# A change to a kernel

A Trainium2 kernel in raw Bass. Each change is traced through the code before it is run; then its result is given, and at the end why.

## The inputs

From the reference program:

~~~python
kernel_name = 'mk_seq_preln_d4_jaxref_r8_fb8ea1'
~~~

The reference program's inputs, by name, type and shape:

~~~text
L0_attn_x: float32 [4, 1024, 128]
L0_attn_W_Q: float32 [128, 128]
L0_attn_W_K: float32 [128, 128]
L0_attn_W_V: float32 [128, 128]
L0_attn_W_O: float32 [128, 128]
L0_ffn_w_gate: float32 [128, 8]
L0_ffn_w_expert: float32 [128, 128]
L0_ffn_b_expert: float32 [128]
L1_attn_qkv_w: float32 [3072, 128]
L1_attn_z_w: float32 [1024, 128]
L1_attn_b_w: float32 [8, 128]
L1_attn_a_w: float32 [8, 128]
L1_attn_conv_w: float32 [3072, 1, 4]
L1_attn_dt_bias: float32 [8]
L1_attn_A_log: float32 [8]
L1_attn_norm_w: float32 [128]
L1_attn_out_w: float32 [128, 1024]
L1_ffn_Wqkv: float32 [6, 128, 3072]
L1_ffn_q_scale: float32 [6, 64]
L1_ffn_k_scale: float32 [6, 64]
L1_ffn_Wo: float32 [6, 1024, 128]
L1_ffn_ln_g: float32 [6, 128]
L1_ffn_ln_b: float32 [6, 128]
L1_ffn_W1: float32 [6, 128, 682]
L1_ffn_b1: float32 [6, 682]
L1_ffn_W2: float32 [6, 341, 128]
L1_ffn_b2: float32 [6, 128]
L2_ffn_gate_w: float32 [8, 128]
L2_ffn_w1: float32 [8, 256, 128]
L2_ffn_w2: float32 [8, 128, 256]
L2_ffn_w3: float32 [8, 256, 128]
L3_attn_Wq: float32 [128, 128]
L3_attn_Wk: float32 [128, 128]
L3_attn_Wv: float32 [128, 128]
L3_attn_Wb: float32 [128, 4]
L3_attn_conv_q_w: float32 [128, 4]
L3_attn_conv_k_w: float32 [128, 4]
L3_attn_conv_v_w: float32 [128, 4]
L3_attn_local_w: float32 [128, 7]
L3_attn_mid_w: float32 [128, 25]
L3_attn_r_w1: float32 [184, 368]
L3_attn_r_b1: float32 [368]
L3_attn_r_w2: float32 [368, 16]
L3_attn_r_b2: float32 [16]
L3_attn_mix_w: float32 [4, 32]
L3_attn_onorm_w: float32 [32]
L3_attn_Wo: float32 [128, 128]
L3_ffn_router_w: float32 [8, 128]
L3_ffn_router_b: float32 [8]
L3_ffn_expert_w: float32 [8, 128, 128]
L3_ffn_expert_b: float32 [8, 128]
~~~

## The kernel

This version passes the check below. Parts that the changes do not touch are left out, as marked.

~~~python
from contextlib import ExitStack
import numpy as np
import concourse.bass as bass
from concourse import mybir
F32 = mybir.dt.float32
U32 = mybir.dt.uint32
ACT = mybir.ActivationFunctionType
ALU = mybir.AluOpType
AX = mybir.AxisListType
ds = bass.ds
P = 128
BATCH = 4
BLOCKS = 8
TILES = BATCH * BLOCKS
# ... lines 15 to 18 left out
class Stage:
# ... lines 20 to 26 left out
    def sb(self, name, shape, dt=F32):
        return self.ctx.enter_context(self.nc.sbuf_tensor(f"{self.name}_{name}", shape, dt))
    def ps(self, name, shape=(P, 512)):
        return self.ctx.enter_context(self.nc.psum_tensor(f"{self.name}_{name}", list(shape), F32))
    def sems(self, names):
        made = {n: self.ctx.enter_context(self.nc.semaphore(f"{self.name}_{n}")) for n in names.split()}
        nums = sorted(sem.num for sem in made.values())
        starts = [n for n in nums if n - 1 not in nums]
        ends = [n + 1 for n in nums if n + 1 not in nums]
        self.ranges = [range(a, b) for a, b in zip(starts, ends)]
        return made
# ... lines 38 to 49 left out
        self.engine, self.sem, self.n = engine, sem, 0
# ... lines 51 to 54 left out
def tile(X, i):
    return X[:, ds(i, 1), :].rearrange("p a d -> p (a d)")
# ... lines 57 to 178 left out
        self.slot, self.ring = {}, {}
# ... lines 180 to 212 left out
        self.slot[key] = len(self.slot_a)
# ... lines 214 to 256 left out
                    v.tensor_scalar(WT[:, 0, :], WT[:, 0, :], HD0 ** -0.5, None, ALU.mult).then_inc(s["zeroed"], 1)
# ... lines 258 to 261 left out
                    v.tensor_copy(Ktok[:, :, :, SLOPE_ROW], slopes[:]).then_inc(s["zeroed"], 1)
# ... lines 263 to 266 left out
def causal_heads(nc, st, X, XNT, c, WT, WOT, Qtok, Ktok, Vaug, pv):
# ... lines 268 to 288 left out
    with nc.Block(no_gpsimd_drain=True) as block:
        @block.tensor
        def _(pe):
# ... lines 292 to 307 left out
            def project(b, n):
# ... lines 309 to 331 left out
            def score(n, r, half):
# ... lines 333 to 429 left out
        def _(a):
# ... lines 431 to 444 left out
            def exps(n, r):
# ... lines 446 to 449 left out
                for half in range(2):
                    for j in WEIGH_HEADS[half]:
                        key = ("weigh", n, r, j)
                        a.wait_ge(s["ring_full"], plan.ring[key] + 1)
                        a.activation(E[:, m % 3, j, 0:w], ring_of(key)[:, 0:w], ACT.Exp).then_inc(s["ring_a"], 1)
            def take_sums(n, k):
                a.wait_ge(s["weighed"], n * ROUNDS0 + CHUNK_END[k] + 1)
                a.activation(sums[:, k, :], pv[:], ACT.Copy).then_inc(s["sums_out"], 1)
            def keep_ring(key, to):
                a.wait_ge(s["ring_full"], plan.ring[key] + 1)
                a.activation(to, ring_of(key), ACT.Copy).then_inc(s["ring_a"], 1)
# ... lines 461 to 500 left out
        def _(v):
            count = {"masked": 0, "rsum": 0}
            def split(b, n):
                key = ("qkv", b, n)
                v.wait_ge(s["slot_full"], plan.slot[key] + 1)
# ... lines 506 to 509 left out
            def row_max(n, r, half):
                key = ("score", n, r, half)
                v.wait_ge(s["slot_full"], plan.slot[key] + 1)
# ... lines 513 to 527 left out
            def join_max(n):
                v.wait_ge(s["slot_v"], plan.slot_read_v(("score", n, ROUNDS0 - 1, 1)))
# ... lines 530 to 570 left out
def l0_ffn_stage(nc, X, XNT, c, w_gate, w_expert, b_expert):
    BANKS = 4
    with Stage(nc, "f0") as st:
# ... lines 574 to 579 left out
        at = st.sb("at", [P, TILES, 8], U32)
# ... lines 581 to 586 left out
        s = st.sems("loaded logits_ready y_ready chosen shifted exps place_ready y_used chain")
        with nc.Block(no_gpsimd_drain=True) as block:
# ... lines 589 to 595 left out
            def _(a):
                a.wait_ge(s["shifted"], 1)
                a.activation(ex[:], ex[:], ACT.Exp).then_inc(s["exps"], 1)
# ... lines 599 to 662 left out
TAPS = 4
RMS_EPS = 1e-6
LEVELS = [1, 2, 4, 8, 16, 32, 64]
def l1_gates_stage(nc, XNT, c, a_b_wT, rows, g_all, beta_all):
    H = HEADS1
    with Stage(nc, "g1") as st:
# ... lines 669 to 672 left out
        s = st.sems("rows_ps ab_ps row_kept rate_ready lin_ready th_ready mag_ready soft_ready done chain act_chain")
        full = [P, TILES, H]
        with nc.Block(no_gpsimd_drain=True) as block:
# ... lines 676 to 682 left out
            def _(a):
                step = Chain(a, s["act_chain"])
                a.wait_ge(s["row_kept"], 1)
                a.activation(bc[:, :, H:], bc[:, :, H:], ACT.Exp).then_inc(s["rate_ready"], 1)
                a.wait_ge(s["lin_ready"], 1)
                a.activation(th[:], ab[:, :, H:], ACT.Tanh, scale=0.5).then_inc(s["th_ready"], 1)
# ... lines 689 to 692 left out
            def _(v):
# ... lines 694 to 698 left out
                v.tensor_tensor(lin[:], ab[:, :, 0:H], bc[:, :, 0:H].broadcast_to(full), ALU.add).then_inc(s["lin_ready"], 1)
# ... lines 700 to 709 left out
                v.tensor_tensor(g_all[:], relu[:], bc[:, :, H:].broadcast_to(full), ALU.mult).then_inc(s["done"], 1)
                v.wait_ge(s["done"], 1)
        st.end_step()
def l1_attention_stage(nc, X, XNT, c, d):
    H = HEADS1
    xnt4 = XNT[:].rearrange("p (b s) -> p b s", b=BATCH)
    with Stage(nc, "a1") as outer:
# ... lines 717 to 723 left out
        with Stage(nc, "a1c") as st:
            s = st.sems("loaded done")
            with nc.Block(no_gpsimd_drain=True) as block:
                @block.sync
                def _(sp):
                    sp.dma_start(rows[:, 0:H], d["L1_attn_dt_bias"].rearrange("(a d) -> a d", a=1)).then_inc(s["loaded"], 16)
                    sp.dma_start(rows[:, H:2 * H], d["L1_attn_A_log"].rearrange("(a d) -> a d", a=1)).then_inc(s["loaded"], 16)
# ... lines 731 to 734 left out
                def _(v):
                    v.wait_ge(s["loaded"], 64)
                    v.tensor_scalar(half_norm[:, 1:2], half_norm[:, 0:1], 0.5, None, ALU.mult).then_inc(s["done"], 1)
                    v.wait_ge(s["done"], 1)
# ... lines 739 to 743 left out
        S = outer.sb("S", [P, G, P])
# ... lines 745 to 751 left out
        with Stage(nc, "a1z") as st:
            s = st.sems("zeroed sums_ps decays_ready")
            sums = st.ps("sums", (P, 3, 4 * P))
            with nc.Block(no_gpsimd_drain=True) as block:
# ... lines 756 to 761 left out
                def _(a):
                    a.wait_ge(s["sums_ps"], 1)
                    a.activation(decays[:].rearrange("p n t h -> p n (t h)"), sums[:, :, 0:TILES * H],
                                 ACT.Exp).then_inc(s["decays_ready"], 1)
                    a.wait_ge(s["decays_ready"], 1)
                @block.vector
                def _(v):
# ... lines 769 to 773 left out
                    v.memset(eps[:], RMS_EPS).then_inc(s["zeroed"], 1)
                    v.wait_ge(s["zeroed"], 1)
# ... lines 776 to 779 left out
SMALL = 5
# ... lines 781 to 783 left out
def delta_chunk_steps(nc, st, X, xnt4, c, d, w, raw_w, taps, half_norm, S, hist, g_all, beta_all, nb_all, XT, T64, xs, eps,
# ... lines 785 to 788 left out
    ga, E, sb, Eincl, Estrict = (st.sb(n, four) for n in ("ga", "E", "sb", "Eincl", "Estrict"))
# ... lines 790 to 794 left out
    bank = [st.ps(f"bank{n}", (P, G, P)) for n in range(8)]
    s = st.sems("xs_ready raw_ps raw_copied conv_ready hist_kept ga_ready dt_ps E_ready sb_ready "
# ... lines 797 to 800 left out
    K, T0 = 0, TAPS - 1
# ... lines 802 to 814 left out
    with nc.Block(no_gpsimd_drain=True) as block:
# ... lines 816 to 830 left out
        def _(pe):
            def turn_weights(n, part):
# ... lines 833 to 838 left out
                else:
                    pe.wait_ge(s["w_ready"], 2 * n + 1)
                    pe.wait_ge(s["scaled"], n + 1)
# ... lines 842 to 1022 left out
        def _(a):
            def keep_weights(n, part):
# ... lines 1025 to 1027 left out
                if part == 0:
# ... lines 1029 to 1034 left out
                    last.then_inc(s["scaled"], 1)
                a.wait_ge(s["w_ps"], 2 * n + 1 + part)
                if part == 0:
# ... lines 1038 to 1040 left out
                    a.activation(into[:, OUT_W, :], bank[2][:, 3, :], ACT.Copy, scale=half_norm[:, 1:2]).then_inc(s["w_ready"], 1)
                else:
                    a.activation(into[:, V_W:V_W + TAPS, :], bank[2][:], ACT.Copy).then_inc(s["w_ready"], 1)
            keep_weights(0, 0)
            keep_weights(0, 1)
            for step in range(steps):
                j, q, r, e = phases(step)
                def evict_z(n):
# ... lines 1049 to 1053 left out
                    if n < 6:
                        a.activation(Zt[:], bank[1][:, :, 0:32], ACT.Copy).then_inc(s["zt_ready"], 1)
                    else:
                        a.activation(Zt6[64:P], bank[1][64:P, :, 0:64], ACT.Copy).then_inc(s["zt_ready"], 1)
                def keep_raw(n, at):
# ... lines 1059 to 1063 left out
                    a.activation(hist[:, n, :, T0:], bank[at][:], ACT.Copy).then_inc(s["raw_copied"], 1)
# ... lines 1065 to 1071 left out
                if e is not None:
# ... lines 1073 to 1075 left out
                    a.activation(yT[:], bank[7][:], ACT.Copy).then_inc(s["yT_ready"], 1)
                if q is not None:
                    a.wait_ge(s["ktok_ps"], q + 1)
                    a.activation(ktok[:, q % 2], bank[3][:], ACT.Copy).then_inc(s["ktok_ready"], 1)
# ... lines 1080 to 1093 left out
                if j is not None:
# ... lines 1095 to 1098 left out
                    a.activation(E[:], bank[7][:], ACT.Exp).then_inc(s["E_ready"], 1)
                if q is not None:
                    a.wait_ge(s["vtok_ps"], q + 1)
                    a.activation(vtok[:, q % 2], bank[3][:], ACT.Copy).then_inc(s["vtok_ready"], 1)
                if q is not None:
# ... lines 1104 to 1107 left out
                    a.activation(T64[quarter(1), :, 32:64], T[quarter(1)], ACT.Copy).then_inc(s["T64a_ready"], 1)
                evict_z(5)
                if q is not None:
                    a.wait_ge(s["t_ps"], q + 1)
                    a.activation(T64[quarter(1), :, 0:32], bank[2][quarter(1), :, 0:32], ACT.Copy).then_inc(s["T64b_ready"], 1)
# ... lines 1113 to 1165 left out
        def _(v):
            chain = Chain(v, s["chain"])
            ident = small[:, SMALL:SMALL + 1, :].broadcast_to(tiny)
            for step in range(steps):
                j, q, r, e = phases(step)
                slot = None if q is None else q % 2
# ... lines 1172 to 1216 left out
                if q is not None:
                    v.wait_ge(s["lev0_ready"], q + 1)
                    v.tensor_tensor(XTc[:], lev[:, 0], ident, ALU.add).then_inc(s["X_ready"], 1)
# ... lines 1220 to 1261 left out
                if q is not None:
# ... lines 1263 to 1268 left out
                    v.tensor_tensor(AT[:, slot], bank[0][:], Eincl[:], ALU.mult).then_inc(s["AT_ready"], 1)
                if q is not None:
# ... lines 1271 to 1274 left out
                    v.tensor_copy(XT[0:64, slot, :, 64:P], bank[4][0:64, :, 0:64]).then_inc(s["x6_ready"], 1)
# ... lines 1276 to 1281 left out
DEPTH = 6
HEADSW = 16
HDW = 64
INNER = HEADSW * HDW
WINDOW = 32
KEYS = WINDOW + P
HALFW = P // 2
# ... lines 1289 to 1294 left out
def scale_rotation(g, scaled, rope, qks):
    for n in range(2):
        last = g.tensor_tensor(scaled[:, 2 * n], rope[:, 2 * n], qks[:, n:n + 1, :].broadcast_to([P, BLOCKS + 1, HDW]), ALU.mult)
        for k in range(2):
            o, p = k * 32, 32 - k * 32
            last = g.tensor_tensor(scaled[:, 2 * n + 1, :, o:o + 32], rope[:, 2 * n + 1, :, o:o + 32],
                                   qks[:, n:n + 1, p:p + 32].broadcast_to([P, BLOCKS + 1, 32]), ALU.mult)
    return last
def l1_ffn_stage(nc, X, padded, XNT, c, d):
    Y = padded[:, 1:TILES + 1, :]
    with Stage(nc, "w") as outer:
        rope = outer.sb("rope", [P, 4, BLOCKS + 1, HDW])
        scaled = outer.sb("scaled", [P, 4, BLOCKS + 1, HDW])
        band = outer.sb("band", [P, BLOCKS, 2 * WINDOW])
        shifts = outer.sb("shifts", [P, 2, P])
        has_prev = outer.sb("has_prev", [P, 2, BLOCKS + 2])
        wqkv = outer.sb("wqkv", [P, 3 * INNER])
        wo = outer.sb("wo", [P, INNER // P, P])
# ... lines 1313 to 1316 left out
        with Stage(nc, "wc") as st:
            s = st.sems("loaded")
            with nc.Block(no_gpsimd_drain=True) as block:
                @block.sync
                def _(sp):
                    sp.dma_start(rope[:], d["const_rope"]).then_inc(s["loaded"], 16)
                    sp.dma_start(band[:], d["const_band"]).then_inc(s["loaded"], 16)
                    sp.dma_start(shifts[:], d["const_shifts"]).then_inc(s["loaded"], 16)
                    sp.dma_start(has_prev[:], d["const_has_prev"]).then_inc(s["loaded"], 16)
# ... lines 1326 to 1328 left out
        def attention_loads(l):
            qkv = d["L1_ffn_Wqkv"][ds(l, 1)].rearrange("a p n -> (a p) n")
            loads = [(qks[:, 0, :], d["L1_ffn_q_scale"][ds(l, 1), :].broadcast_to([P, HDW])),
                     (qks[:, 1, :], d["L1_ffn_k_scale"][ds(l, 1), :].broadcast_to([P, HDW])),
                     (wqkv[:, 0:2 * INNER], qkv[:, 0:2 * INNER]),
                     (wo[:], d["L1_ffn_Wo"][ds(l, 1)].rearrange("a (k p) n -> (a p) k n", p=P))]
            for k in range(2):
                at = 2 * INNER + k * INNER // 2
                loads.append((wqkv[:, at:at + INNER // 2].rearrange("p (a d) -> p a d", d=HDW),
                              qkv[:, 2 * INNER:3 * INNER].rearrange("p (a k d) -> p a k d", k=2, d=HDW)[:, :, k, :]))
            return loads
        def unit_loads(l):
            loads = [(w1[:], d["L1_ffn_W1"][ds(l, 1)].rearrange("a p n -> (a p) n")),
                     (w2[UNITS - 2 * P:UNITS - 2 * P + 1, 2, :], d["L1_ffn_b2"][ds(l, 1), :]),
                     (gb[:, 0:1], d["L1_ffn_ln_g"][ds(l, 1), :].rearrange("a p -> p a")),
                     (gb[:, 1:2], d["L1_ffn_ln_b"][ds(l, 1), :].rearrange("a p -> p a"))]
            for n, (k0, k1) in enumerate(PIECES):
                loads.append((w2[0:k1 - k0, n, :], d["L1_ffn_W2"][ds(l, 1), k0:k1, :].rearrange("a p n -> (a p) n")))
                for half in range(2):
                    loads.append((b1[0:k1 - k0, half, n:n + 1],
                                  d["L1_ffn_b1"][ds(l, 1), half * UNITS + k0:half * UNITS + k1].rearrange("a p -> p a")))
            return loads
        with Stage(nc, "wl") as st:
            s = st.sems("loaded scaled_ready")
            with nc.Block(no_gpsimd_drain=True) as block:
                @block.sync
                def _(sp):
                    loads = attention_loads(0)
                    for dst, src in loads:
                        sp.dma_start(dst, src).then_inc(s["loaded"], 16)
                    sp.wait_ge(s["loaded"], 16 * len(loads))
                @block.gpsimd
                def _(g):
                    g.wait_ge(s["loaded"], 16 * len(attention_loads(0)))
                    scale_rotation(g, scaled, rope, qks).then_inc(s["scaled_ready"], 1)
                    g.wait_ge(s["scaled_ready"], 1)
# ... lines 1365 to 1375 stand in the diff
            s = st.sems("added")
            with nc.Block(no_gpsimd_drain=True) as block:
                @block.vector
                def _(v):
# ... lines 1380 to 1391 stand in the diff
    rot, part = (XNT[:, n * 2 * INNER:(n + 1) * 2 * INNER].rearrange("p (n h d) -> p n h d", n=2, d=HDW)
                 for n in range(2))
    norm = st.sb("norm", [P, 2, H])
    rnorm = st.sb("rnorm", [P, 2, H])
    least, primed = st.sb("least", [P, H]), st.sb("primed", [P, 2])
    qT = st.sb("qT", [P, 2, A, P])
    kT = st.sb("kT", [P, 2, A, KEYS])
    sc = st.sb("sc", [P, H, LOOK])
    smax, total, rtotal = (st.sb(n, [P, H]) for n in ("smax", "total", "rtotal"))
    pc = st.sb("pc", [P, H, LOOK])
    pT = st.sb("pT", [P, A, P])
    o = st.sb("o", [P, H, HDW])
    oT = st.sb("oT", [P, INNER // P, P])
# ... lines 1405 to 1411 stand in the diff
    Q, K = 0, 1
    bank = {Q: 0, K: 2}
    def two_banks(ps, k):
# ... lines 1415 to 1423 stand in the diff
                         (ATTEND, "probs_ready total_in total_ready pT_ps pT_ready o_ps o_ready oT_ps oT_ready out_ps added")):
        for name in names.split():
# ... lines 1426 to 1432 stand in the diff
        def before(engine, name, each=1):
            if count(name, k - 1) > 0:
                engine.wait_ge(s[name], each * count(name, k - 1))
        @block.sync
        def _(sp):
            if project is not None:
                now(sp, "v_ready")
                if attend is not None:
                    now(sp, "o_ps")
                for p in range(2):
                    cols = slice(p * A * HDW, (p + 1) * A * HDW)
                    at = p * LOOK
                    sp.dma_start(v_look[at:at + WINDOW, w, 0, :], v_all[P - WINDOW:P, u, cols]).then_inc(s["v_moved"], 16)
                    sp.dma_start(v_look[at + WINDOW:at + LOOK, w, 0, :], v_all[0:WINDOW, w, cols]).then_inc(s["v_moved"], 16)
                    for n in range(1, W):
                        sp.dma_start(v_look[at:at + LOOK, w, n, :], v_all[(n - 1) * WINDOW:(n + 1) * WINDOW, w, cols]
                                     ).then_inc(s["v_moved"], 16)
# ... lines 1450 to 1459 stand in the diff
                g.tensor_tensor(kT[:, w, :, 0:WINDOW], kT[:, u, :, P:KEYS],
                                has_prev[:, 1, ds(project % BLOCKS, 1)].unsqueeze(2).broadcast_to([P, A, WINDOW]),
                                ALU.mult).then_inc(s["kT_kept"], 1)
            if project is not None:
                for n, (part_in, summed, rnorm_in, done) in enumerate((("k_part", "k_sum", "k_rnorm", "k_rot"),
                                                                       ("q_part", "q_sum", "q_rnorm", "q_rot"))):
                    at = 1 - n
                    now(g, part_in)
                    g.tensor_tensor(rot[:, at], rot[:, at], part[:, at], ALU.add).then_inc(s[summed], 1)
                    now(g, rnorm_in, 2)
                    now(g, summed)
                    g.tensor_tensor(rot[:, at], rot[:, at], spread(rnorm[:, at, :], HDW), ALU.mult).then_inc(s[done], 1)
            if score is not None:
                now(g, "max_ready")
                g.tensor_tensor(sc[:], sc[:], spread(smax[:], LOOK), ALU.subtract).then_inc(s["less_max"], 1)
# ... lines 1475 to 1482 stand in the diff
        @block.scalar
        def _(a):
            def square(n, ready, done):
                now(a, ready)
                a.activation(sq[:, n].rearrange("p h d -> p (h d)"), two_banks(front, bank[n]),
                             ACT.Square).then_inc(s[done], 1)
            def root(n, ready, done):
                now(a, ready)
                a.activation(norm[:, n, :], norm[:, n, :], ACT.Sqrt).then_inc(s[done], 1)
            if attend is not None:
                before(a, "less_max")
                before(a, "pT_ps")
                before(a, "total_in")
                a.activation(flat(pc[:]), flat(sc[:]), ACT.Exp, scale=QK_SCALE).then_inc(s["probs_ready"], 1)
            if project is not None:
                a.activation(primed[:, 1:2], primed[:, 0:1], ACT.Sqrt)
                root(K, "k_norm_in", "k_root")
                before(a, "q_norm_in")
                square(Q, "q_ps", "sq_q")
            if attend is not None:
# ... lines 1503 to 1518 stand in the diff
                             ACT.Copy).then_inc(s["kT_ready"], 1)
# ... lines 1520 to 1525 stand in the diff
                square(K, "k_ps", "sq_k")
            if project is not None:
                now(a, "qT_ps")
                a.activation(qT[:, w], front[:, bank[Q]:bank[Q] + 2, :].rearrange("p k (h n) -> p (k h) n", n=P),
# ... lines 1530 to 1538 stand in the diff
                for i in range(A):
                    last = pe.transpose(front[:, first + i // 4, (i % 4) * P:(i % 4 + 1) * P],
# ... lines 1541 to 1548 stand in the diff
                for i in range(A):
                    last = pe.transpose(back[:, i // 4, (i % 4) * P:(i % 4 + 1) * P],
                                        pc[:, 2 * i:2 * i + 2, :].rearrange("p h x -> p (h x)"), c.ident)
                last.then_inc(s["pT_ps"], 1)
            if score is not None:
                before(pe, "qT_ready")
                before(pe, "kT_ready")
                before(pe, "kT_kept")
                before(pe, "sc_ready")
                for i in range(A):
                    for n in range(W):
                        for p in range(2):
                            r = slice(p * HDW, (p + 1) * HDW)
                            last = pe.matmul(scored[n * WINDOW:(n + 1) * WINDOW, p, i * LOOK:(i + 1) * LOOK],
# ... lines 1563 to 1585 stand in the diff
                        for p in range(2):
                            r = slice(p * LOOK, (p + 1) * LOOK)
                            last = pe.matmul(back[n * WINDOW:(n + 1) * WINDOW, p, i * HDW:(i + 1) * HDW],
                                             pT[r, i, n * WINDOW:(n + 1) * WINDOW],
                                             v_look[r, w, n, i * HDW:(i + 1) * HDW], start=True, stop=True)
                last.then_inc(s["o_ps"], 1)
            if project is not None:
                now(pe, "k_rot")
                now(pe, "v_ready")
                turn(K, bank[K], "kT_ps")
            if attend is not None:
                now(pe, "o_ready")
                for i in range(INNER // P):
# ... lines 1599 to 1612 stand in the diff
                for i in range(INNER // P):
                    last = pe.matmul(back[:, 0, 0:P], oT[:, i, :], wo[:, i, :], start=(i == 0), stop=(i == INNER // P - 1))
                last.then_inc(s["out_ps"], 1)
        @block.vector
        def _(v):
            def rotate(n, ready, turned, done):
                src = front[:, bank[n]:bank[n] + 2, :].rearrange("p k (h d) -> p (k h) d", d=HDW)
                cos = scaled[:, 2 * n, ds(project % BLOCKS, 1), :].broadcast_to([P, H, HDW])
                sin = scaled[:, 2 * n + 1, ds(project % BLOCKS, 1), :]
                if n == Q:
                    now(v, ready)
                else:
                    before(v, ready)
                before(v, turned)
                v.tensor_tensor(rot[:, n], src, cos, ALU.mult)
                for i in range(2):
                    p0, p1 = i * 32, 32 - i * 32
                    last = v.tensor_tensor(part[:, n, :, p0:p0 + 32], src[:, :, p1:p1 + 32],
                                           sin[:, :, p0:p0 + 32].broadcast_to([P, H, 32]), ALU.mult)
                last.then_inc(s[done], 1)
            def invert(n, root_in, done):
                now(v, root_in)
# ... lines 1635 to 1641 stand in the diff
                mine = Y[:, ds(n + 1, 1), :].rearrange("p a d -> p (a d)")
# ... lines 1643 to 1653 stand in the diff
                now(v, "total_in")
# ... lines 1655 to 1670 stand in the diff
                    now(v, "probs_ready")
                v.tensor_tensor(by_parity(sc[:]), scored[:].rearrange("p k (a x) -> p k a x", x=LOOK),
                                band[:, ds(score % BLOCKS, 1), :].unsqueeze(1).broadcast_to([P, 2, A, LOOK]),
                                ALU.add).then_inc(s["sc_ready"], 1)
                now(v, "sc_ready")
                v.tensor_reduce(smax[:], sc[:], AX.X, ALU.max).then_inc(s["max_ready"], 1)
            if attend == TILES - 1:
                add_out(attend)
                v.wait_ge(s["added"], TILES)
    with nc.Block(no_gpsimd_drain=True) as block:
        @block.sync
        def _(sp):
            for dst, src in loads:
                sp.dma_start(dst, src).then_inc(s["units_loaded"], 16)
# ... lines 1685 to 1691 stand in the diff
            v.memset(least[:], 1e-12)
            v.memset(Y[:, 0:1, :], 0.0)
            v.memset(Y[:, TILES + 1:TILES + 3, :], 0.0)
            v.memset(primed[:], 0.0).then_inc(s["pads_zeroed"], 1)
            v.wait_ge(s["pads_zeroed"], 1)
# ... lines 1697 to 1709 stand in the diff
            sp.wait_ge(s["units_loaded"], 16 * len(loads))
    st.end_step()
def geglu_steps(nc, st, Y, c, shifts, w1, w2, b1, gb, loads, scaled, rope, qks):
    GROUPS = TILES // G
    PER_BATCH = BLOCKS // G
    stats, mv = st.sb("stats", [P, G, 6]), st.sb("mv", [P, G, 2])
    var, std, rstd = (st.sb(n, [P, G]) for n in ("var", "std", "rstd"))
    xn = st.sb("xn", [P, G, P])
    xnT = st.sb("xnT", [P, 2, G * P])
    gate, hid = st.sb("gate", [P, 3, G * P]), st.sb("hid", [P, 2, 3, G * P])
    xf, xnp = st.ps("xf", (P, G, P)), st.ps("xnp", (P, G * P))
    ap_, gp = st.ps("ap", (P, 2, 512)), st.ps("gp", (P, 2, 512))
    outp = st.ps("outp", (P, 2, G, P))
    s = st.sems("ones_set shifted stats_done aggr_done var_ready std_ready rstd_done xn_ready xn_ps xnT_ready a_ps g_ps "
                "gate_ready hid_ready out_ps added "
                "next_loaded next_scaled")
    with nc.Block(no_gpsimd_drain=True) as block:
        @block.sync
        def _(sp):
            for dst, src in loads:
                sp.dma_start(dst, src).then_inc(s["next_loaded"], 16)
            if loads:
                sp.wait_ge(s["next_loaded"], 16 * len(loads))
# ... lines 1733 to 1735 left out
        def _(g):
            g.memset(hid[:, :, 2, :], 1.0).then_inc(s["ones_set"], 1)
            g.wait_ge(s["ones_set"], 1)
            if loads:
                g.wait_ge(s["next_loaded"], 16 * len(loads))
                scale_rotation(g, scaled, rope, qks).then_inc(s["next_scaled"], 1)
                g.wait_ge(s["next_scaled"], 1)
        @block.scalar
        def _(a):
            def root(i):
                a.wait_ge(s["var_ready"], i + 1)
                a.activation(std[:], var[:], ACT.Sqrt).then_inc(s["std_ready"], 1)
# ... lines 1748 to 1758 left out
            root(0)
            keep_turned(0)
            for i in range(GROUPS):
                if i + 1 < GROUPS:
                    root(i + 1)
# ... lines 1764 to 1828 left out
        def _(v):
# ... lines 1830 to 1862 left out
            def accumulate(i):
                v.wait_ge(s["out_ps"], i + 1)
                v.tensor_tensor(Y[:, tiles_of(i), :], outp[:, i % 2], Y[:, tiles_of(i), :], ALU.add).then_inc(s["added"], 1)
# ... lines 1866 to 1881 left out
def l2_attention_stage(nc, X, XN, XNT, c):
    with Stage(nc, "a2") as st:
# ... lines 1884 to 1895 left out
        s = st.sems("xs_ready xv_ready norm2_ready norm_ready diag_ready row_ready rrow_done dots_ready sim_ready "
                    "exps out_ready out_used added ones_set chain")
        with nc.Fori(0, BATCH) as b:
            with nc.Block(no_gpsimd_drain=True) as block:
                @block.scalar
                def _(a):
                    a.activation(xs[:], XNT[:, ds(b * SEQ, SEQ)], ACT.Copy).then_inc(s["xs_ready"], 1)
# ... lines 1903 to 1905 left out
                    a.activation(rrow[:], wide[:, 0, :], ACT.Copy).then_inc(s["rrow_done"], 1)
                    for t in range(BLOCKS):
                        a.wait_ge(s["sim_ready"], t + 1)
                        a.activation(E[:, t, :], sim[:, t % 2, :], ACT.Exp).then_inc(s["exps"], 1)
                @block.gpsimd
                def _(g):
                    g.memset(xv[:, :, P:P + 1], 1.0)
                    g.tensor_copy(xv[:, :, 0:P], XN[:, ds(b * BLOCKS, BLOCKS), :]).then_inc(s["xv_ready"], 1)
# ... lines 1914 to 1971 left out
def l2_ffn_stage(nc, X, XNT, c, gate_w, w1, w2, w3):
    with Stage(nc, "f2") as outer:
# ... lines 1974 to 1984 left out
        with Stage(nc, "f2s") as st:
            full = [P, TILES, EXPERTS]
            NG = TILES // G
            lg, size, gap, first, second, rest = (st.sb(n, full) for n in ("lg", "size", "gap", "first", "second", "rest"))
# ... lines 1989 to 1991 left out
            at = st.sb("at", [P, TILES, 8], U32)
# ... lines 1993 to 2001 left out
            s = st.sems("logits_ready shifted1 exps h1_ready h3_ready th_ready act_ready y_ready y_used chain")
            work = [(g, e) for g in range(NG) for e in range(EXPERTS)]
            with nc.Block(no_gpsimd_drain=True) as block:
                @block.scalar
                def _(a):
                    a.wait_ge(s["shifted1"], 1)
                    a.activation(ex1[:], ex1[:], ACT.Exp)
                    a.activation(ex2[:], ex2[:], ACT.Exp).then_inc(s["exps"], 1)
# ... lines 2010 to 2113 left out
PATHS = 4
PAIRS = [(0, 1), (0, 2), (0, 3), (1, 2), (1, 3), (2, 3)]
FEATS = HEADS3 * (2 * PATHS + len(PAIRS))
# ... lines 2117 to 2129 left out
def l3_paths_stage(nc, outer, XN, XNT, c, d, outs):
# ... lines 2131 to 2140 left out
    with Stage(nc, "a3w") as st:
        s = st.sems("loaded scaled")
        with nc.Block(no_gpsimd_drain=True) as block:
            @block.sync
            def _(sp):
                loads = [(proj[:, n, :], d[f"L3_attn_W{w}"]) for n, w in enumerate("qkv")]
# ... lines 2147 to 2151 left out
                sp.wait_ge(s["loaded"], 16 * len(loads))
            @block.vector
            def _(v):
# ... lines 2155 to 2158 left out
                v.tensor_scalar(taps[:], taps[:], 0.5, None, ALU.mult).then_inc(s["scaled"], 1)
                v.wait_ge(s["scaled"], 1)
# ... lines 2161 to 2171 left out
def l3_paths_steps(nc, st, XNT, c, b, proj, wb, taps, wide_taps, raw, act, qk, vh, lm, bp, nbp, rnq, k_tok, outs):
# ... lines 2173 to 2175 left out
    root = st.sb("root", [P, CHUNKS3])
    tb = st.sb("tb", [P, CHUNKS3])
    s = st.sems("raw_ready raw_copied conv_ready th_ready silu_ready sq_ready small_ps tanh_ready sums_ready "
# ... lines 2179 to 2183 left out
    with nc.Block(no_gpsimd_drain=True) as block:
# ... lines 2185 to 2231 left out
        def _(a):
            for n in range(3):
                a.wait_ge(s["raw_ready"], n + 1)
                a.activation(raw[:, n, TAPS - 1:], rawp[:, n, :], ACT.Copy).then_inc(s["raw_copied"], 1)
# ... lines 2236 to 2244 left out
            a.activation(k_tok[:, :, b, :], rawp[:, 0].rearrange("p (n e) -> p n e", e=CHUNK3),
                         ACT.Copy).then_inc(s["ktok_kept"], 1)
# ... lines 2247 to 2249 left out
            a.activation(root[:], ss[:], ACT.Sqrt).then_inc(s["roots_ready"], 1)
# ... lines 2251 to 2253 left out
            a.activation(outs[:, mine, 3, :], by_tile(rawp[:, 1]), ACT.Copy).then_inc(s["path_kept"], 1)
            a.wait_ge(s["path_ps"], 2)
            a.activation(outs[:, mine, 0, :], by_tile(rawp[:, 2]), ACT.Copy).then_inc(s["path_kept"], 1)
            a.wait_ge(s["path_ps"], 3)
            a.activation(outs[:, mine, 1, :], by_tile(mid[:]), ACT.Copy).then_inc(s["path_kept"], 1)
# ... lines 2259 to 2305 left out
def l3_chunk_steps(nc, st, c, small, within, qk, bp, nbp, rnq, k_tok, outs):
    H = HEADS3
# ... lines 2308 to 2310 left out
    sb, N, T, Zt = (st.sb(n, tiny) for n in ("sb", "N", "T", "Zt"))
    lev = st.sb("lev", [P, SMALL] + tiny[1:])
    AT, XT = (st.sb(n, [P, 2] + tiny[1:]) for n in ("AT", "XT"))
    S, R, u = (st.sb(n, [P, BATCH, 32]) for n in ("S", "R", "u"))
# ... lines 2315 to 2318 left out
    s = st.sems("gq_ps sb_ready N_ready lev_ready zt_ps zt_ready T_ready x_ps X_ready AT_ready k_ps R_ready u_ps u_ready s_ps "
# ... lines 2320 to 2324 left out
    with nc.Block(no_gpsimd_drain=True) as block:
        @block.tensor
        def _(pe):
# ... lines 2328 to 2337 left out
            for step in range(steps):
# ... lines 2339 to 2359 left out
                def look(n):
# ... lines 2361 to 2365 left out
                    each(ms, per_batch(kps), chan(1, r), per_batch(S)).then_inc(s["k_ps"], 1)
# ... lines 2367 to 2405 left out
        def _(a):
            for step in range(steps):
                q, r = phases(step)
                if q is not None:
                    for n in range(1, SMALL):
# ... lines 2411 to 2413 left out
                        a.activation(Zt[:], ztp[:], ACT.Copy).then_inc(s["zt_ready"], 1)
                if r is not None:
# ... lines 2416 to 2418 left out
                    a.activation(oT[:].rearrange("p b (n e) -> p n b e", n=PER), ops[:].rearrange("p (n b) e -> p n b e", n=PER),
                                 ACT.Copy).then_inc(s["o_kept"], 1)
# ... lines 2421 to 2436 left out
        def _(v):
            ident = small[:, SMALL:SMALL + 1, :].broadcast_to(tiny)
# ... lines 2439 to 2441 left out
            for step in range(steps):
# ... lines 2443 to 2448 left out
                def subtract(n):
# ... lines 2450 to 2452 left out
                    v.wait_ge(s["k_ps"], k + 1)
# ... lines 2454 to 2484 left out
                if q is not None:
                    v.wait_ge(s["lev_ready"], SMALL * q + 1)
                    v.tensor_tensor(XT[:, q % 2], lev[:, 0], ident, ALU.add).then_inc(s["X_ready"], 1)
# ... lines 2488 to 2499 left out
                if r is not None:
                    v.wait_ge(s["turned"], r + 1)
                    v.tensor_tensor(by_batch[:, :, r, 2, :].rearrange("p b (h d) -> p b h d", h=H),
                                    ztp[:].rearrange("p (b a) e -> p b a e", b=BATCH),
                                    rnq[:, :, r, :].unsqueeze(3).broadcast_to([P, BATCH, H, HD3]), ALU.mult).then_inc(s["o_ready"], 1)
            v.wait_ge(s["o_ready"], BLOCKS)
    st.end_step()
def l3_router_stage(nc, outer, X, XNT, c, d, outs):
    HC = [(0, P), (P, 2 * P), (2 * P, HIDDEN3 + 1)]
    Q = HEADS3 * PATHS
# ... lines 2510 to 2514 left out
    wo = outer.sb("wo", [P, P])
# ... lines 2516 to 2520 left out
    with Stage(nc, "a3v") as st:
        pr = st.ps("pr", (P, P))
        s = st.sems("loaded row_ps done")
        with nc.Block(no_gpsimd_drain=True) as block:
            @block.sync
            def _(sp):
                loads = [(rw1a[:], d["L3_attn_r_w1"][0:P, :]), (rw1b[0:FEATS, :], d["L3_attn_r_w1"][P:P + FEATS, :]),
# ... lines 2528 to 2543 left out
            def _(v):
# ... lines 2545 to 2552 left out
                last.then_inc(s["done"], 1)
                v.wait_ge(s["done"], 1)
        st.end_step()
    with Stage(nc, "a3s") as st:
        sq4 = st.sb("sq4", [P, G, PATHS, P])
        prod = st.sb("prod", [P, G, NP, P])
        mean, square, dev = (st.sb(n, [P, G, PATHS, HEADS3]) for n in ("mean", "square", "dev"))
# ... lines 2560 to 2574 left out
        s = st.sems("sq4_ready sums_ready F_ready FT_ps FT_ready h1_ready th_ready hid_ready hT_ps hT_ready lg_ready shifted "
# ... lines 2576 to 2579 left out
        with nc.Block(no_gpsimd_drain=True) as block:
            @block.tensor
            def _(pe):
# ... lines 2583 to 2596 left out
                def project(g):
# ... lines 2598 to 2677 left out
            def _(v):
# ... lines 2679 to 2684 left out
                def crosses(g, x):
                    first, count = [(0, 3), (3, 2), (5, 1)][x]
# ... lines 2687 to 2811 left out
            at = st.sb("at", [P, TILES, 8], U32)
# ... lines 2813 to 2913 left out
def build(nc, d, out, stages):
    with ExitStack() as ctx:
        def sb(name, shape):
            return ctx.enter_context(nc.sbuf_tensor(name, shape, F32))
# ... lines 2918 to 2921 left out
        for k, stage in enumerate(SUBLAYERS):
            if k in stages:
                with ExitStack() as inner:
                    padded = inner.enter_context(nc.sbuf_tensor(f"XN{k}", [P, TILES + 3, P], F32))
                    XN = padded[:, 1:TILES + 1, :]
# ... lines 2927 to 2955 left out
def more_constants():
# ... lines 2957 to 2971 left out
    has_prev = np.ones((P, 2, BLOCKS + 2))
# ... lines 2973 to 2976 left out
    first = (np.arange(BLOCKS)[None, :] * P + np.arange(P)[:, None] // WINDOW * WINDOW - WINDOW)[:, :, None]
# ... lines 2978 to 3018 left out
~~~

## The check

Each version is built for the chip and then run in the instruction-level simulator with its race detector on. The run must end, and the outputs must be finite and agree with the reference within bounds. A version can fail by a data race, a semaphore race, a deadlock, NaN or inf, wrong values, a read of memory that it has not written, or a refusal by the build. The simulator fills memory that was never written with NaN and refuses most reads of bytes that still belong to an earlier tile. The race detector takes semaphore waits and drains, with what follows from them, as order. Queue order serves between TensorE's matmuls and transposes, except in the row-tile case below; on another engine it does not order a compute instruction's write after an earlier compute instruction's read, whatever the distance. It also counts as data races, when nothing orders them, two engines on one PSUM bank and 32-partition quadrant, reads included; two matmuls from different row tiles of one tiling mode into one bank and quadrant; and two Pool instructions in which different Q7 cores both read or both write the same 16 partitions, the cores being counted from each operand's start partition. A wait on an engine's compute instruction covers its earlier compute instructions. Most reads of SBUF or PSUM bytes last written under another tensor's name are refused, padding included.

## Change 1, to the kernel above

~~~diff
--- before.py
+++ after.py
@@ -1365,11 +1365,11 @@
             st.end_step()
         with nc.Fori(0, DEPTH - 1) as l:
             with Stage(nc, "wa") as st:
-                window_attention_steps(nc, st, padded, XNT, c, scaled, band, has_prev, shifts, wqkv, wo, unit_loads(l))
+                window_attention_steps(nc, st, padded, XNT, c, scaled, band, has_prev, wqkv, wo, unit_loads(l))
             with Stage(nc, "wf") as st:
                 geglu_steps(nc, st, Y, c, shifts, w1, w2, b1, gb, attention_loads(l + 1), scaled, rope, qks)
         with Stage(nc, "wal") as st:
-            window_attention_steps(nc, st, padded, XNT, c, scaled, band, has_prev, shifts, wqkv, wo, unit_loads(DEPTH - 1))
+            window_attention_steps(nc, st, padded, XNT, c, scaled, band, has_prev, wqkv, wo, unit_loads(DEPTH - 1))
         with Stage(nc, "wfl") as st:
             geglu_steps(nc, st, Y, c, shifts, w1, w2, b1, gb, [], scaled, rope, qks)
         with Stage(nc, "wx") as st:
@@ -1380,12 +1380,11 @@
                     v.tensor_tensor(X[:], X[:], Y, ALU.add).then_inc(s["added"], 1)
                     v.wait_ge(s["added"], 1)
             st.end_step()
-def window_attention_steps(nc, st, Y, XNT, c, scaled, band, has_prev, shifts, wqkv, wo, loads):
+def window_attention_steps(nc, st, Y, XNT, c, scaled, band, has_prev, wqkv, wo, loads):
     H, A, W = HEADSW, HEADSW // 2, P // WINDOW
     LOOK = 2 * WINDOW
     MOVES = 2 * (W + 1)
-    y = st.sb("y", [P, 2, P])
-    xsT = st.sb("xsT", [P, 2, P])
+    xT = st.sb("xT", [P, 2, BLOCKS * P + 1])
     v_all = st.sb("v_all", [P, 2, INNER])
     v_look = st.sb("v_look", [P, 2, W, A * HDW])
     sq = st.sb("sq", [P, 2, H, HDW])
@@ -1405,7 +1404,7 @@
     front = st.ps("front", (P, 4, 512))
     scored = st.ps("scored", (P, 2, 512))
     back = st.ps("back", (P, 2, 512))
-    s = st.sems("y_copied xsT_ps xsT_ready q_ps k_ps v_ps v_ready v_moved sq_q sq_k k_norm_in q_norm_in k_root q_root k_rnorm q_rnorm "
+    s = st.sems("xT_ps xT_ready q_ps k_ps v_ps v_ready v_moved sq_q sq_k k_norm_in q_norm_in k_root q_root k_rnorm q_rnorm "
                 "q_part k_part q_sum q_rot k_sum k_rot qT_ps kT_ps qT_ready kT_ready kT_kept scores_ps "
                 "sc_ready max_ready less_max probs_ready total_in total_ready pT_ps pT_ready o_ps o_ready "
                 "oT_ps oT_ready out_ps added zeroed pads_zeroed units_loaded")
@@ -1415,9 +1414,10 @@
         return ps[:, k:k + 2, :].rearrange("p k n -> p (k n)")
     def by_parity(x):
         return x.rearrange("p (a k) x -> p k a x", k=2)
-    TURN, PROJECT, SCORE, ATTEND = range(4)
+    FETCH, TURN, PROJECT, SCORE, ATTEND = range(-1, 4)
     begins = {}
-    for stage, names in ((TURN, "y_copied xsT_ps xsT_ready k_ps sq_k"),
+    for stage, names in ((FETCH, "xT_ps xT_ready"),
+                         (TURN, "k_ps sq_k"),
                          (PROJECT, "q_ps v_ps v_ready v_moved sq_q k_norm_in q_norm_in k_root q_root k_rnorm q_rnorm q_part k_part "
                                    "q_sum q_rot k_sum k_rot qT_ps kT_ps qT_ready kT_ready"),
                          (SCORE, "kT_kept scores_ps sc_ready max_ready less_max"),
@@ -1426,7 +1426,9 @@
             begins[name] = stage
     def count(name, step):
         return min(step - begins[name] + 1, TILES)
-    def pipeline_step(block, k, turn_in=None, project=None, score=None, attend=None):
+    def x_of(n):
+        return xT[:, n // BLOCKS % 2, n % BLOCKS * P:(n % BLOCKS + 1) * P]
+    def pipeline_step(block, k, fetch=None, turn_in=None, project=None, score=None, attend=None):
         u, w = k % 2, (k + 1) % 2
         def now(engine, name, each=1):
             engine.wait_ge(s[name], each * count(name, k))
@@ -1450,10 +1452,6 @@
                 now(sp, "v_moved", 16 * MOVES)
         @block.gpsimd
         def _(g):
-            if turn_in is not None:
-                before(g, "xsT_ps")
-                g.tensor_copy(y[:, u], Y[:, ds(turn_in + 1, 1), :].rearrange("p a d -> p (a d)")
-                              ).then_inc(s["y_copied"], 1)
             if score is not None and project is not None:
                 before(g, "kT_ready")
                 before(g, "scores_ps")
@@ -1475,8 +1473,6 @@
                 if project is not None:
                     now(g, "kT_kept")
                 now(g, "less_max")
-            if turn_in is not None:
-                now(g, "y_copied")
             if project is not None:
                 now(g, "k_rot")
                 now(g, "q_rot")
@@ -1503,16 +1499,12 @@
                 now(a, "pT_ps")
                 before(a, "o_ps")
                 a.activation(flat(pT[:]), two_banks(back, 0), ACT.Copy).then_inc(s["pT_ready"], 1)
-            if turn_in is not None:
-                now(a, "xsT_ps")
-                before(a, "v_ps")
-                a.activation(xsT[:, u, :], back[:, 1, 0:P], ACT.Copy).then_inc(s["xsT_ready"], 1)
             if project is not None:
+                root(Q, "q_norm_in", "q_root")
+                a.activation(primed[:, 1:2], primed[:, 0:1], ACT.Exp)
                 now(a, "v_ps")
                 before(a, "v_moved", 16 * MOVES)
                 a.activation(v_all[:, w, :], two_banks(front, bank[K]), ACT.Copy).then_inc(s["v_ready"], 1)
-                root(Q, "q_norm_in", "q_root")
-                a.activation(primed[:, 1:2], primed[:, 0:1], ACT.Exp)
                 now(a, "kT_ps")
                 a.activation(kT[:, w, :, WINDOW:KEYS],
                              front[:, bank[K]:bank[K] + 2, :].rearrange("p k (h n) -> p (k h) n", n=P),
@@ -1520,6 +1512,12 @@
             if attend is not None:
                 now(a, "oT_ps")
                 a.activation(flat(oT[:]), two_banks(back, 0), ACT.Copy).then_inc(s["oT_ready"], 1)
+            if fetch is not None:
+                buf, at = fetch // BLOCKS % 2, fetch % BLOCKS * P
+                now(a, "xT_ps")
+                a.activation(xT[0:HALFW, buf, at:at + P], front[0:HALFW, bank[Q], 0:P], ACT.Copy)
+                a.activation(xT[HALFW:P, buf, at + 1:at + 1 + P], front[HALFW:P, bank[Q], 0:P],
+                             ACT.Copy).then_inc(s["xT_ready"], 1)
             if turn_in is not None:
                 if project is not None:
                     now(a, "k_norm_in")
@@ -1530,9 +1528,9 @@
                              ACT.Copy).then_inc(s["qT_ready"], 1)
         @block.tensor
         def _(pe):
-            def product(n, first, done, slot):
+            def product(n, first, done, which):
                 for i in range(2):
-                    last = pe.matmul(front[:, first + i, :], xsT[:, slot, :], wqkv[:, (2 * n + i) * 512:(2 * n + i + 1) * 512],
+                    last = pe.matmul(front[:, first + i, :], x_of(which), wqkv[:, (2 * n + i) * 512:(2 * n + i + 1) * 512],
                                      start=True, stop=True)
                 last.then_inc(s[done], 1)
             def turn(n, first, done):
@@ -1541,8 +1539,10 @@
                                         rot[:, n, 2 * i:2 * i + 2, :].rearrange("p h d -> p (h d)"), c.ident)
                 last.then_inc(s[done], 1)
             if project is not None:
+                if project == 0:
+                    before(pe, "xT_ready")
                 before(pe, "qT_ready")
-                product(Q, bank[Q], "q_ps", w)
+                product(Q, bank[Q], "q_ps", project)
             if attend is not None:
                 now(pe, "probs_ready")
                 before(pe, "added")
@@ -1563,23 +1563,12 @@
                                              qT[r, u, i, n * WINDOW:(n + 1) * WINDOW],
                                              kT[r, u, i, n * WINDOW:n * WINDOW + LOOK], start=True, stop=True)
                 last.then_inc(s["scores_ps"], 1)
-            if turn_in is not None:
-                x = back[:, 1, 0:P]
-                now(pe, "y_copied")
-                if attend is not None:
-                    now(pe, "pT_ready")
-                pe.matmul(x[0:HALFW], y[:, u, 0:HALFW], c.ident, start=True, stop=True)
-                pe.matmul(x[HALFW:P], y[:, u, HALFW:P], shifts[:, 0, :], start=True, stop=False)
-                pe.matmul(x[HALFW:P, 0:1], y[:, w, HALFW:P], has_prev[:, 0, ds(turn_in % BLOCKS, 1)], start=False,
-                          stop=True).then_inc(s["xsT_ps"], 1)
             if project is not None:
                 before(pe, "sq_k")
                 now(pe, "k_part")
-                product(2, bank[K], "v_ps", w)
+                product(2, bank[K], "v_ps", project)
             if attend is not None:
                 now(pe, "pT_ready")
-                if turn_in is not None:
-                    now(pe, "xsT_ready")
                 pe.wait_ge(s["v_moved"], 16 * MOVES * (attend + 1))
                 for i in range(A):
                     for n in range(W):
@@ -1599,14 +1588,23 @@
                     last = pe.transpose(back[:, i // 4, (i % 4) * P:(i % 4 + 1) * P],
                                         o[:, 2 * i:2 * i + 2, :].rearrange("p h d -> p (h d)"), c.ident)
                 last.then_inc(s["oT_ps"], 1)
+            if fetch is not None:
+                if project is not None:
+                    now(pe, "q_part")
+                    now(pe, "sq_q")
+                else:
+                    before(pe, "xT_ready")
+                pe.transpose(front[:, bank[Q], 0:P], tile(Y, fetch + 1), c.ident).then_inc(s["xT_ps"], 1)
             if turn_in is not None:
-                now(pe, "xsT_ready")
+                before(pe, "xT_ready")
                 if project is not None:
                     now(pe, "kT_ready")
-                product(K, bank[K], "k_ps", u)
+                product(K, bank[K], "k_ps", turn_in)
             if project is not None:
                 now(pe, "q_rot")
                 now(pe, "sq_q")
+                if fetch is not None:
+                    now(pe, "xT_ready")
                 turn(Q, bank[Q], "qT_ps")
             if attend is not None:
                 now(pe, "oT_ready")
@@ -1635,7 +1633,11 @@
                 v.tensor_tensor(norm[:, n, :], norm[:, n, :], least[:], ALU.max).then_inc(s[done], 1)
                 v.wait_ge(s[done], 2 * project + 1)
                 v.reciprocal(rnorm[:, n, :], norm[:, n, :]).then_inc(s[done], 1)
-            def square_sums(n, norm_in, used):
+            def square_sums(n, squared, norm_in, used):
+                if n == Q:
+                    now(v, squared)
+                else:
+                    before(v, squared)
                 before(v, used, 2)
                 v.tensor_reduce(norm[:, n, :], sq[:, n], AX.X, ALU.add).then_inc(s[norm_in], 1)
             def add_out(n):
@@ -1643,11 +1645,11 @@
                 v.wait_ge(s["out_ps"], n + 1)
                 v.tensor_tensor(mine, back[:, 0, 0:P], mine, ALU.add).then_inc(s["added"], 1)
             if project is not None:
-                rotate(K, "sq_k", "kT_ps", "k_part")
+                rotate(K, "k_ps", "kT_ps", "k_part")
             if attend is not None and attend >= 1:
                 add_out(attend - 1)
             if project is not None:
-                square_sums(K, "k_norm_in", "k_rnorm")
+                square_sums(K, "sq_k", "k_norm_in", "k_rnorm")
             if attend is not None:
                 now(v, "probs_ready")
                 v.tensor_reduce(total[:], pc[:], AX.X, ALU.add).then_inc(s["total_in"], 1)
@@ -1655,16 +1657,15 @@
                 v.reciprocal(rtotal[:], total[:]).then_inc(s["total_ready"], 1)
             if project is not None:
                 invert(K, "k_root", "k_rnorm")
-                rotate(Q, "sq_q", "qT_ps", "q_part")
-                square_sums(Q, "q_norm_in", "q_rnorm")
+                square_sums(Q, "sq_q", "q_norm_in", "q_rnorm")
+                rotate(Q, "q_ps", "qT_ps", "q_part")
+                invert(Q, "q_root", "q_rnorm")
             if attend is not None:
                 now(v, "o_ps")
                 now(v, "total_ready")
                 v.tensor_tensor(by_parity(o[:]), back[:].rearrange("p k (a d) -> p k a d", d=HDW),
                                 rtotal[:].rearrange("p (a k) -> p k a", k=2).unsqueeze(3).broadcast_to([P, 2, A, HDW]),
                                 ALU.mult).then_inc(s["o_ready"], 1)
-            if project is not None:
-                invert(Q, "q_root", "q_rnorm")
             if score is not None:
                 now(v, "scores_ps")
                 if attend is not None:
@@ -1685,7 +1686,7 @@
             sp.wait_ge(s["zeroed"], 3)
         @block.gpsimd
         def _(g):
-            for buffer in (y[:, 1], kT[:, 0, :, 0:WINDOW], v_all[:, 1]):
+            for buffer in (xT[:, :, 0:1], kT[:, 0, :, 0:WINDOW], v_all[:, 1]):
                 last = g.memset(buffer, 0.0).then_inc(s["zeroed"], 1)
         @block.vector
         def _(v):
@@ -1697,13 +1698,14 @@
         @block.scalar
         def _(a):
             a.wait_ge(s["pads_zeroed"], 1)
+            a.wait_ge(s["zeroed"], 3)
         @block.tensor
         def _(pe):
             pe.wait_ge(s["zeroed"], 3)
         def tile_of(k, stage):
             return k - stage if 0 <= k - stage < TILES else None
-        for k in range(TILES + 3):
-            pipeline_step(block, k, turn_in=tile_of(k, TURN), project=tile_of(k, PROJECT), score=tile_of(k, SCORE),
+        for k in range(-1, TILES + 3):
+            pipeline_step(block, k, fetch=tile_of(k, FETCH), turn_in=tile_of(k, TURN), project=tile_of(k, PROJECT), score=tile_of(k, SCORE),
                           attend=tile_of(k, ATTEND))
         @block.sync
         def _(sp):
~~~

### Trace

1. The hunks in order.
- Callers and signature: `shifts` is no longer passed to `window_attention_steps`.
- `y` and `xsT` are replaced by `xT`, shape [P, 2, 1025].
- Semaphores `y_copied xsT_ps xsT_ready` are replaced by `xT_ps xT_ready`.
- New stage FETCH = -1; `x_of(n)` slices `xT`.
- GpSimd: the copy into `y` and both its waits go.
- ScalarE: the `xsT` copy goes; `root(Q)` moves before the `v_all` copy; two new copies read `front` bank 0 into `xT`.
- TensorE: `product` reads `x_of`; the shift matmuls into `back` bank 1 go; a new transpose of `tile(Y, fetch + 1)` writes `front` bank 0.
- VectorE: `rotate` now waits on `k_ps` and `q_ps` in place of `sq_k` and `sq_q`; `square_sums` gains those waits and, for Q, moves ahead of `rotate`; `invert(Q)` moves up.
- Zeroing covers `xT[:, :, 0:1]`; ScalarE waits `zeroed` 3; the loop starts at k = -1.

2. Counts. `count(name, step) = min(step - begins + 1, 32)`. At step k: fetch = k+1, turn_in = k, project = k-1, score = k-2, attend = k-3. At k = -1, `now(a, "xT_ps")` waits for 1, and `before(pe, "xT_ready")` has count 0 and is skipped. At k = 0 the transpose waits `xT_ready` 1, the copy of tile 0, and so does `product(K)` on tile 0. At k = 30, fetch = 31 and the count is 32. At k = 31, `before(pe, "xT_ready")` is 32, which is reached. The counts match the increments.

3. Layout of `xT`. For fetch = 0: buf 0, at 0; the low half goes to columns 0:128, the high half to 1:129. For fetch = 7: at 896, high half 897:1025, inside 1025. `x_of(1)` reads columns 128:256; on the high half column 128 is the last token of tile 0, written at k = -1. Column 0 of the high half is written only by the memset, so each batch starts with zero. Every byte read has a writer under the name `xT`, and TensorE waits `zeroed` 3 first. The ScalarE write of low-half column 0 follows the memset through the new `a.wait_ge(s["zeroed"], 3)`.

4. Reuse of `xT`. The high-half write at k covers columns at+1 to at+128. TensorE at k reads tiles k and k-1, whose columns end at `at`, so within a batch the ranges are disjoint. Tile 16 overwrites tile 0 at k = 15; tile 0's columns were last read at k = 2 (column 128, by `x_of(1)`), before the transpose whose `xT_ps` ScalarE waits on. That closes the overwrite.

5. Operands. The transpose takes an fp32 SBUF tile into PSUM; the copies read PSUM from partitions 0 and 64 and write the same partitions. All are legal. SBUF: 8200 bytes per partition replace 2048; the stage total cannot be formed from the printed lines.

6. `front` bank 0 around the new transpose. It waits `now(pe, "q_part")` and `now(pe, "sq_q")`, so both readers of the Q product are done. At k = 0 it waits for the copy of tile 0. `turn(Q)` waits `now(pe, "xT_ready")` before overwriting the bank. `product(Q)` at k = 1 needs the copy from k = 0: `before(pe, "xT_ready")` under `project == 0` gives count 2, which is that copy. Later steps are held by `before(pe, "qT_ready")`. No gap here.

7. `tile(Y, fetch + 1)` against `add_out`. `mine` is `Y[n + 1]`; `add_out(attend - 1)` at step k writes tile k-4. The transpose read that tile at step k-5, and `out_ps` follows it on TensorE. Ordered by `v.wait_ge(s["out_ps"], n + 1)`.

8. Q banks on two readers. ScalarE `square(Q)` reads banks 0 and 1. VectorE now runs `square_sums(Q)` first, with `now(v, squared)` on `sq_q`, and only then `rotate(Q)`. That wait precedes the PSUM read in the queue, so the two reads cannot overlap.

9. K banks on two readers. At step k ScalarE runs `square(K, "k_ps", "sq_k")`: `now(a, "k_ps")`, then an activation reading `two_banks(front, 2)`, banks 2 and 3 on all 128 partitions. At step k+1 VectorE runs `rotate(K, "k_ps", "kT_ps", "k_part")`, reading `front[:, 2:4]`. Its waits are `before(v, ready)` and `before(v, turned)`. The old `ready` was `sq_k`; it is now `k_ps`. Does anything else put the read after the square?
- k = 0 and 1: at k = -1 and k = 0 VectorE has no work in `pipeline_step`. At k = 1, `before(v, "k_ps")` waits for count 1. `before(v, "kT_ps")` has count(0) = 0 - 1 + 1 = 0 and is skipped. ScalarE at k = 0 waits for the same `k_ps` value 1. One increment releases both engines onto banks 2 and 3.
- The `sq_k` wait now sits in `square_sums(K)`, which comes after `rotate(K)` in the VectorE queue, so it does not cover the three reads.
- Middle step, k = 10: VectorE's earlier waits in step 9 (`q_root`, `o_ps`, `scores_ps`) all come from instructions placed before `product(K)` on TensorE or before `square(K)` on ScalarE. `kT_ps` also precedes `product(K)`. No chain passes through `sq_k`.

The Trainium skill, page "PSUM — Partial Sum Buffer", states that a ScalarE read with a VectorE read on one bank and quadrant raises a collision, even at disjoint columns. The check counts this pair as a data race. It stands unordered from tile 0 on.

10. Overwrite of the K banks. `product(2, ...)` waits `before(pe, "sq_k")` and `now(pe, "k_part")`, so both readers finish before the V product lands.

11. Removed waits. `now(pe, "pT_ready")` stays in the attend block. `now(pe, "xsT_ready")` guarded `back` bank 1, which the fetch no longer uses. `before(a, "v_ps")` guarded `xsT` only; step 4 covers its successor.

12. Deadlock from the reorder? ScalarE `root(Q)` needs `q_norm_in`, which needs `sq_q`, issued earlier on ScalarE, and VectorE's earlier waits `probs_ready`, `k_root`, also earlier. `v_ps` needs `k_part`, first on VectorE. The transpose needs `q_part`, which needs only `q_ps` and the previous `qT_ps`. `o_ps` needs `pT_ready` and the older `v_moved`. `xT_ready` needs `xT_ps`, issued before `turn(Q)`. No cycle forms.

13. Weighing. The indexing, counts and bank 0 hand-over close. One fault remains: `square(K)` of step 0 and `rotate(K)` of step 1 read banks 2 and 3 on the same increment of `k_ps`, with no order on any schedule. It is met in the first layer's first tile, before any output is compared. The forecast is a data race reported as a PSUM bank conflict.

Verdict before the run: it fails with a data race (chance of passing: 4 in 100).

### Result

The version failed with a data race.

~~~text
PsumBankConflict: PSUM bank conflict (core 0): Activation READ(wa_front) and the earlier DVE READ(wa_front) both use PSUM bank 2, partitions 0-31, and nothing orders them: the earlier instruction is DVE instruction #3905 and engine Activation is only synchronized with DVE instructions through #3902.
Prior Instruction I-39112 : DVE TensorTensor out=[dt.float32@XNT3_set+3104:[[4096, 128], [64, 16], [1, 32]]] in=[dt.float32@wa_front_set+1024:[[2048, 128], [64, 16], [1, 32]], dt.float32@w_scaled_set+1760:[[2304, 128], [0, 16], [1, 32]]] op=AluOpType.mult  update:S[wa_k_part]++1
Current Instruction I-39010 : ACT Activation wait:S[wa_k_ps]>=1 out=[dt.float32@wa_sq_set+1024:[[2048, 128], [1, 1024]]] in=[dt.float32@wa_front_set+1024:[[2048, 128], [1, 1024]], 0, 1, 0] func=ActivationFunctionType.Square  update:S[wa_sq_k]++1
~~~

## Trying a fix

Step 9 found this: `wa_k_ps>=1` released ScalarE's Square (I-39010) while `rotate(K)`'s last multiply (I-39112) read PSUM bank 2. Passing `sq_k` again as `ready` supplies the missing order; the Q call already has it from `square_sums(Q)`, so only the K call changes.

~~~diff
--- before.py
+++ after.py
@@ -1646,5 +1646,5 @@
                 v.tensor_tensor(mine, back[:, 0, 0:P], mine, ALU.add).then_inc(s["added"], 1)
             if project is not None:
-                rotate(K, "k_ps", "kT_ps", "k_part")
+                rotate(K, "sq_k", "kT_ps", "k_part")
             if attend is not None and attend >= 1:
                 add_out(attend - 1)
~~~

`before(v, "sq_k")` at step k waits for count k, which the square of step k-1 supplies, so all three reads of banks 2 and 3 follow it. ScalarE issues that square without needing the later `rotate(K)`, so no cycle forms. The bank 0 hand-over and the reuse of `xT` close by the waits printed. The remaining risk is a second fault that the early stop hid, in left-out lines or in values. Chance of passing: 90 in 100.

The patched version passed the check.

The run confirms that the `sq_k` wait closes the bank conflict and that, with it in place, the rest of change 1 passes the check; the patched version was not run on a chip. The patch cures the fault with one real order. It gives up the overlap of `square(K)` with the next step's `rotate(K)`, which the bank rule forbids. The `sq_k` wait that `square_sums(K)` gained is now redundant but harmless.

## Why change 1 failed

The rule is the check's: two engines on one PSUM bank and quadrant need an order, reads included. Before the change, the `sq_k` wait at the head of `rotate` kept the pair apart; the change left it only in `square_sums`, behind the three reads. By the Trainium skill, page "PSUM — Partial Sum Buffer", such read pairs, when they overlap, raise `PSUM_COLLISION` and mostly return wrong data.

On a chip the results could be wrong whenever the reads overlap (not run on a chip).

The trace in hindsight. Step 9 decided it, and the passing run bears it out: restoring that one wait was enough. One clause of step 12 is too narrow: `q_part` does not need "only `q_ps` and the previous `qT_ps`", since `rotate(Q)` also stands in the VectorE queue behind `invert(K)` and `square_sums(Q)`, with their waits on `k_root` and `sq_q`. Both are issued on ScalarE before the copies that wait for the transpose. The other waits ahead of `rotate(Q)` on other engines are on `probs_ready`, also issued earlier on ScalarE, and on signals of the step before, so still no cycle forms. Step 5 left the SBUF total unformed, and the runs show that the build accepted it. The first run stopped at the conflict; the run of the patched version went to the end and agreed with the reference, which supports the layout and reuse of `xT` in steps 3 and 4.

To carry over. When a change weakens a PSUM reader's wait from another reader's semaphore to the producer's, list every engine that reads or writes that bank in the same 32-partition quadrant, and find what still orders each pair of accesses, in either direction. A wait moved behind the read in the queue does not cover it.
